# A change to a kernel

A Trainium2 kernel in raw Bass. Each change is traced through the code before it is run; then its result is given, and at the end why.

## The inputs

From the reference program:

~~~python
kernel_name = 'mk_decoder_preln_d1_seqx_r4_9ad3fe'
~~~

The reference program's inputs, by name, type and shape:

~~~text
x: float32 [16, 128, 256]
ctx_1024: float32 [16, 128, 256]
L0_attn_latent_w: float32 [256, 72]
L0_attn_latent_b: float32 [72]
L0_attn_Wd_w: float32 [16, 256, 72]
L0_attn_Wd_b: float32 [16, 72]
L0_attn_out_w: float32 [1152, 256]
L0_attn_out_b: float32 [256]
L0_xattn_w: float32 [1, 1, 256]
L0_xattn_u: float32 [1, 1, 256]
L0_ffn_router_w: float32 [8, 256]
L0_ffn_w_gate: float32 [8, 512, 256]
L0_ffn_w_up: float32 [8, 512, 256]
L0_ffn_w_down: float32 [8, 256, 512]
~~~

## The kernel

This version passes the check below. Parts that the changes do not touch are left out, as marked.

~~~python
import numpy as np
import concourse.bass as bass
from concourse import mybir
from contextlib import ExitStack
B, T, C = 16, 128, 256
H, L = 16, 72
NE, F = 8, 512
GB = 4
NG = B // GB
NU = NG * 16
EPS = 1e-5
TN = B * T
TW = 256
CAP = TN + TW
NT = (2 * TN + NE * (TW - 1)) // TW
PHASES = [-(-(2 * n - NE * (TW - 1)) // TW) for n in (TN * 3 // 4, TN * 7 // 8)] + [NT]
# ... lines 17 to 23 left out
UNITS = [(k, g, hq, b0 + b) for k, (g, hq, b0, nb) in enumerate(BLOCKS) for b in range(nb)]
LAST_UNIT = {k: n for n, (k, *_) in enumerate(UNITS)}
def phase(j):
    return sum(j >= z for z in PHASES)
def schedule():
# ... lines 29 to 69 left out
    def transposed(kind, g, b0, nb):
        for k in range(2):
            yield from tr_turn()
            emit("tx", kind, g, b0, nb, k)
# ... lines 74 to 217 left out
    def turn(n, k=1):
        for _ in range(k):
            now[0] += 1
            credit[0] = min(credit[0] + st["share"], st["share"] + 0.1)
            for i, parts_ in enumerate(beside):
# ... lines 223 to 230 left out
    def finish(n, until):
        st["rush"] = True
        while not until():
            assert any(p and p[0][0] <= n for p in beside)
            for i, parts_ in enumerate(beside):
# ... lines 236 to 242 left out
    st.update(rush=False, quick=False)
    q_steps = {}
    for k in range(1, len(BLOCKS)):
        a, b = max(0, LAST_UNIT.get(k - 2, 0)), LAST_UNIT[k - 1] - 1
        for m, j in enumerate(range(0, 4, GB // BLOCKS[k][3])):
            q_steps.setdefault(min(b, a + m), []).append((k, j))
    waiting, loaded = [], [False]
    def load_w(j, k):
        if j < NT:
            if phase(j) in planned:
                emit("lw", j, k)
# ... lines 254 to 288 left out
    st.update(quick=True, pace=PACE_TILES, share=SHARE_TILES, gap=GAP_TILES)
# ... lines 290 to 322 left out
        emit("up", j, 1)
        beside_turn(j + 3)
        split_w(j, 2)
        emit("sh", j, 1)
        beside_turn(j + 3)
        if j:
            emit("dn", j - 1)
        beside_turn(j + 3)
    emit("dn", NT - 1)
    return order
class Waits:
    def __init__(self, eng):
        self.eng, self.met = eng, {}
    def wait_ge(self, sem, value):
        if value > self.met.get(id(sem), 0):
            self.met[id(sem)] = value
            self.eng.wait_ge(sem, value)
def build(nc, x, ctxin, lw, lb, wd, wdb, ow, ob, xw, xu, rw, wf, out, xs, xd):
    fp32 = mybir.dt.float32
    f32r = mybir.dt.float32r
    i32 = mybir.dt.int32
    ALU = mybir.AluOpType
    ACT = mybir.ActivationFunctionType
    AX = mybir.AxisListType
    ORDER = schedule()
    place, total = {}, {}
# ... lines 349 to 354 stand in the diff
        return sum(s[0] == name for s in ORDER[:at])
    ctx = ExitStack()
    with ctx:
        def sb(name, shape, dt=fp32, stack=ctx):
            return stack.enter_context(nc.sbuf_tensor(name, shape, dt))
        def sem(name):
            return ctx.enter_context(nc.semaphore(name))
        X = sb("X", [128, B, C])
        XN = sb("XN", [128, GB, C])
        EX = sb("EX", [128, GB, C])
        WK = [sb(f"WK{i}", [128, GB, C]) for i in range(2)]
        arena = sb("arena", [128, 3072])
# ... lines 367 to 373 stand in the diff
        Mr = sb("Mr", [128, GB, NE], f32r)
        SL = sb("SL", [128, NG, 2, GB], i32)
        PI = sb("PI", [1, 2 * NT], i32)
        TKS = sb("TKS", [128, NG, 2, GB, 2])
        TK = sb("TK", [128, NT, 2, 2])
        with ExitStack() as s0:
# ... lines 380 to 386 stand in the diff
        KT = [sb(f"KT{i}", [L, 512], fp32, s1) for i in range(2)]
        V = [sb(f"V{i}", [128, 2, GB, L], f32r, s1) for i in range(2)]
        Vf = sb("Vf", [128, GB, L], fp32, s1)
        qT = [sb(f"qT{i}", [L, 4, 512], fp32, s1) for i in range(2)]
        Ow = sb("Ow", [L, 2, H, C], f32r, s1)
        Lw = sb("Lw", [128, 2, 2, L], f32r, s1)
        obr = sb("obr", [1, 2, C], f32r, s1)
        onr = sb("onr", [1, 128], f32r, s1)
        EB = [sb(f"EB{i}", [128, 4, 128], fp32, s1) for i in range(2)]
        PT = sb("PT", [128, 2, 512], f32r, s1)
        ZT = sb("ZT", [L, 2, 512], f32r, s1)
        maskr = sb("maskr", [128, 4, 128], f32r, s1)
        identr = sb("identr", [128, 128], f32r, s1)
        s1.close()
        xnTs = [xnTa, xnTb]
        WF = [sb(f"WF{i}", [128, 2, 3072], f32r) for i in range(2)]
        WR = [arena, sb("WR1", [128, 3072])]
        XG = [cxa[:, 512 * i:512 * i + 512].rearrange("p (a c) -> p a c", a=2) for i in range(NX)]
        GT = [sb(f"GT{i}", [128, 2, 2, TW], f32r) for i in range(2)]
        SG = [sb(f"SG{i}", [128, 512]) for i in range(2)]
        HF = [sb(f"HF{i}", [128, 512]) for i in range(2)]
        HR = [sb(f"HR{i}", [128, 2, 4, TW], f32r) for i in range(2)]
        Y = [sb(f"Y{i}", [128, 2, C]) for i in range(2)]
        P = [ctx.enter_context(nc.psum_tensor(f"P{i}", [128, 512], fp32)) for i in range(6)]
        PO = ctx.enter_context(nc.psum_tensor("PO", [128, 2, 512], fp32))
        QB, SB, PTB, YB, TR = P[0], [P[1], P[2]], P[3], P[4], P[5]
# ... lines 413 to 434 left out
        ew = piece(2)
        rwf = piece(16)
        rt = piece(14 * 32).rearrange("p (n b e) -> p n b e", n=14, e=NE)
        io = piece(32).rearrange("p (b e) -> p b e", e=NE)
        ios = piece(32).rearrange("p (b e) -> p b e", e=NE)
        obf = piece(256)
        RUN = piece(NE)
        ecap = piece(NE)
        jio = piece(NT)
        big = piece(NT * NE).rearrange("p (j e) -> p j e", e=NE)
        big2 = piece(NT * NE).rearrange("p (j e) -> p j e", e=NE)
        pl = piece(16 * NE).rearrange("p (n e) -> p n e", e=NE)
        pj = piece(8 * NT).rearrange("p (n j) -> p n j", j=NT)
        assert off[0] <= 1794
        rWd = arena[:, 0:2304].rearrange("p (k h l) -> p k h l", k=2, h=H)
        rOw = raw[:, :].rearrange("p (h c) -> p h c", h=H)
        rLw = arena[:, 2304:2304 + 2 * L].rearrange("p (k l) -> p k l", k=2)
        mf = EX[:, 0:2, :].rearrange("p a (b s) -> p (a b) s", s=128)
        ut_f = EX[:, 2, 0:128]
        pad = EX[:, 3, 0:144].rearrange("p (a c) -> p a c", c=2)
        xv = x.rearrange("b t c -> t b c")
        cv = ctxin.rearrange("b t c -> t b c")
        ov = out.rearrange("b t c -> t b c")
        outr = out.rearrange("b t c -> (b t) c")
        ep, ev, FA, FB, FC = (arena[:, 518 * i:518 * i + 517] for i in range(5))
        cu, cw = cxa[:, 1024:1536], cxa[:, 1536:2048]
        epv = ep[:, 0:516].rearrange("p (b j) -> p b j", j=129)[:, :, 1:129]
        evv = ev[:, 0:516].rearrange("p (b j) -> p b j", j=129)[:, :, 1:129]
        cuv, cwv = (a[:, 0:512].rearrange("p (b j) -> p b j", j=128) for a in (cu, cw))
        trv = TR[:, :].rearrange("p (b j) -> p b j", j=128)
        def fwd(a):
            return a[:, 0:516].rearrange("p (b j) -> p b j", j=129)[:, :, 0:128]
        def bwd(a):
            return a[:, 1:517].rearrange("p (b j) -> p b j", j=129)[:, :, 1:129]
        s_x = [sem(f"x_loaded{g}") for g in range(NG)]
        s_small, s_wd, s_ow, s_ctx = sem("small_loaded"), sem("wd_loaded"), sem("ow_loaded"), sem("ctx_loaded")
        s_fill = sem("padding_filled")
        s_cpool, s_cact, s_cdve = sem("pool_constants"), sem("act_constants"), sem("dve_constants")
# ... lines 473 to 479 stand in the diff
        s_q, s_qt = sem("queries"), sem("queries_ready")
        s_S, s_max, s_exp, s_rcp, s_prob = sem("scores"), sem("row_max"), sem("exps"), sem("row_rcp"), sem("probs")
        s_T, s_pthi, s_ptlo = sem("probs_transposed"), sem("pt_hi"), sem("pt_lo")
        s_Y, s_zthi, s_ztlo = sem("mixed"), sem("zt_hi"), sem("zt_lo")
        s_O, s_add = sem("projected"), sem("x1_added")
        s_w1, s_wexp, s_evv, s_wcu, s_wcw = sem("ctx_transposed"), sem("ek"), sem("ekv"), sem("cur_k"), sem("cur_kv")
        s_scan, s_wsum, s_wrcp, s_wb, s_wk = sem("scans"), sem("wkv_sums"), sem("wkv_rcp"), sem("wkv_transposed"), sem("wkv_ready")
        s_nr, s_sig, s_ex, s_x2p, s_x2d = sem("half_rstd"), sem("gate"), sem("gated"), sem("x2_by_pool"), sem("x2_by_dve")
        s_lg, s_lgc, s_r2, s_rexp, s_rank, s_run, s_slot, s_wgt = (sem(n) for n in (
            "logits", "logits_copied", "choices", "gate_exps", "ranks", "run_counts", "slots", "weights"))
        s_pe_, s_pr = sem("plan_experts"), sem("plan_rows")
        s_xd = [sem(f"xd_stored{i}") for i in range(5)]
        s_sc = [sem(f"slots_scattered{i}") for i in range(5)]
        s_out = [sem(f"x2_stored{i}") for i in range(5)]
        s_tk = [sem(f"tokens_loaded{i}") for i in range(4)]
        s_wf = [[sem(f"w_loaded{i}_{k}") for k in range(3)] for i in range(2)]
        s_xg = [sem(f"rows_gathered{i}") for i in range(NX)]
        s_whi, s_wlo = [sem(f"w_hi{k}") for k in range(3)], [sem(f"w_lo{k}") for k in range(3)]
        s_tg, s_gthi, s_gtlo = sem("rows_transposed"), sem("gt_hi"), sem("gt_lo")
        s_up, s_silu, s_h, s_hrhi, s_hrlo = sem("gate_up"), sem("silu"), sem("hidden"), sem("hr_hi"), sem("hr_lo")
# ... lines 500 to 507 stand in the diff
        bn_count, sig_before, heads = {}, {}, {}
        q_heads = 0
        x2_count = {"p": 0, "d": 0}
        x2_at = {}
        for at, s in enumerate(ORDER):
            name, a = s[0], s[1:]
# ... lines 514 to 520 stand in the diff
                last = (s_vf, nth(*s))
            elif name == "w1":
                last = (s_evv, nth(*s))
            elif name == "wb":
                last = (s_wk, nth(*s))
            elif name == "lgc":
                last = (s_lgc, nth(*s))
            elif name == "r3":
                last = (s_run, nth(*s))
            elif name == "q":
                q_heads += GB // BLOCKS[a[0]][3]
                heads[s] = q_heads
            elif name == "x2":
                who = "d" if a[3] else "p"
                x2_count[who] += 1
                x2_at[a[0], a[2]] = (s_x2d if a[3] else s_x2p, x2_count[who])
            elif name == "nmb":
                xn_free[a[0], a[1], a[2]] = last_xn
# ... lines 539 to 546 stand in the diff
            return 1 + max(n for n, u in enumerate(UNITS) if u[1] == g)
        def q_upto(g):
            return max(nth(*s) for s in heads if BLOCKS[s[1]][0] == g)
        def sync_program(e):
            sp = Waits(e)
            x_load = lambda g: e.dma_start(X[:, GB * g:GB * g + GB, :], xv[:, GB * g:GB * g + GB, :]).then_inc(s_x[g], 16)
            x_load(0)
            for dst, src in ((lbc[0:L, :], lb.rearrange("(l a) -> l a", a=1)),
                             (lbb, lb.rearrange("(a l) -> a l", a=1).broadcast_to([128, L])),
                             (wdb_s[0:L, :], wdb), (xws, xw), (xus, xu), (rwf, rw),
                             (obf[0:1, :], ob.rearrange("(a c) -> a c", a=1)), (rLw, lw)):
                e.dma_start(dst, src).then_inc(s_small, 16)
            e.dma_start(rWd, wd).then_inc(s_wd, 16)
            e.dma_start(rOw, ow).then_inc(s_ow, 16)
            for g in range(1, NG):
                x_load(g)
            sp.wait_ge(s_padset, 2)
            for k in range(2):
                e.dma_start(xs.rearrange("(a p r) c -> a p (r c)", a=2, p=128)[k], EX[:, 3, 0:144]).then_inc(s_fill, 16)
            sp.wait_ge(s_rowset, 1)
            e.dma_start(xd[TN:TN + 1, :], WK[0][0:1, 0, :]).then_inc(s_fill, 16)
            def load_ctx(g):
                if g == 0:
                    sp.wait_ge(s_owhi, 4)
                    sp.wait_ge(s_owlo, 4)
                else:
# ... lines 573 to 583 left out
            def load_w(j, k):
# ... lines 585 to 595 left out
                v = e.value_load(PI[0:1, j:j + 1], min_val=0, max_val=NE - 1)
                e.dma_start(WR[i][:, a:b], wf[bass.ds(v, 1), :, a:b].rearrange("a p n -> (a p) n")).then_inc(s_wf[i][k], 16)
            def load_tk(j):
# ... lines 599 to 604 left out
                v = e.value_load(PI[0:1, NT + j:NT + j + 1], min_val=0, max_val=NE * CAP - TW)
                e.dma_start(TK[:, j, :, :], xs[bass.ds(v, TW), :].rearrange("(p a) c -> p a c", a=2)).then_inc(s_tk[j % 4], 16)
            for name, *a in ORDER:
# ... lines 608 to 611 left out
                elif name == "xd":
                    store_xn(*a)
                elif name == "lw":
                    load_w(*a)
                elif name == "ltk":
                    load_tk(*a)
            sp.wait_ge(s_acc, 32 * NT)
            for i in range(5):
                sp.wait_ge(s_sc[i], SCATTERS[i])
                sp.wait_ge(s_out[i], 16)
                sp.wait_ge(s_xd[i], 16)
        def tensor_program(e):
            pe = Waits(e)
            def mm3(o, lt, rt_, start, stop, skip=False):
                for n, (a, b) in enumerate(((0, 0), (0, 1), (1, 0))):
                    r = e.matmul(o, lt(a), rt_(b), start=start and n == 0, stop=stop and n == 2, skip_group_check=skip)
                return r
            def tr_wait(*s):
                if tr_free[s]:
                    pe.wait_ge(*tr_free[s])
            def transpose_xn(kind, g, b0, nb, k):
                pe.wait_ge(s_xn, 2 * nth("xn", kind, g, b0, nb - 2))
                pe.wait_ge(s_cpool, POOLC["ident"])
                tr_wait("tx", kind, g, b0, nb, k)
                for b in range(b0, b0 + nb):
                    p = e.transpose(TR[:, 128 * b:128 * b + 128], XN[:, b, 128 * k:128 * k + 128], ident[:, :])
# ... lines 638 to 644 stand in the diff
                for k in range(2):
                    p = mm3(TR[0:L, :], lambda a: Lw[:, a, k, :], lambda a: xnT[:, a, k, :], k == 0, k == 1)
                p.then_inc(s_kt, 1)
            def values(g, h):
                xnT = xnTs[g % 2]
                if h == 0:
                    tr_wait("va", g, h)
                for b in (2 * h, 2 * h + 1):
                    for k in range(2):
                        p = mm3(TR[:, L * b:L * b + L], lambda a: xnT[:, a, k, 128 * b:128 * b + 128],
                                lambda a: Lw[:, a, k, :], k == 0, k == 1)
                p.then_inc(s_va, 1)
            def queries(k, j0, alt):
                g, hq, b0, nb = BLOCKS[k]
# ... lines 659 to 665 stand in the diff
                c = slice(128 * b0, 128 * b0 + W)
                for m, j in enumerate(range(j0, j0 + GB // nb)):
                    for k_ in range(2):
                        p = mm3(Q[0:L, W * m:W * m + W], lambda a: Wd[:, a, k_, 4 * hq + j, :], lambda a: xnT[:, a, k_, c], k_ == 0, k_ == 1)
                p.then_inc(s_q, 1)
            def scores(n):
                kb, g, hq, b = UNITS[n]
                i, S, k_ = kb % 2, SB[n % 2], KT[g % 2]
                c = 128 * (b - BLOCKS[kb][2])
                pe.wait_ge(s_cact, ACTC["mask"])
                pe.wait_ge(s_exp, 4 * (n - 1))
                e.matmul(S[:, :], identr[:, :], maskr[:, :, :].rearrange("p a b -> p (a b)"), start=True, stop=False, skip_group_check=True)
                pe.wait_ge(s_qt, q_done(kb))
                pe.wait_ge(s_kth, nth("kt", g))
                for j in range(4):
                    p = e.matmul(S[:, 128 * j:128 * j + 128], qT[i][:, j, c:c + 128], k_[:, 128 * b:128 * b + 128],
                                 start=False, stop=True, skip_group_check=True)
                p.then_inc(s_S, 1)
            def transpose_probs(n):
                pe.wait_ge(s_prob, n + 1)
                pe.wait_ge(s_ptlo, n)
                for j in range(4):
                    p = e.transpose(PTB[:, 128 * j:128 * j + 128], EB[n % 2][:, j, :], ident[:, :])
                p.then_inc(s_T, 1)
            def mix(n):
                _, g, hq, b = UNITS[n]
# ... lines 692 to 696 left out
                pe.wait_ge(s_ztlo, n)
                mm3(YB[0:L, :], lambda a: v[:, a, b, :], lambda a: PT[:, a, :], True, True).then_inc(s_Y, 1)
            def project(n):
                k, g, hq, b = UNITS[n]
                o = PO[:, b // 2, 256 * (b % 2):256 * (b % 2) + 256]
                if hq == 0:
                    pe.wait_ge(s_cdve, DVEC["ob"])
                    pe.wait_ge(s_add, before("add", ORDER.index(("O", n))))
                    for a in range(2):
                        e.matmul(o, onr[:, :], obr[:, a, :], start=a == 0 and b % 2 == 0, stop=False, skip_group_check=True)
                pe.wait_ge(s_ztlo, n + 1)
                pe.wait_ge(s_owlo, hq + 1)
                for j in range(4):
                    p = mm3(o, lambda a: ZT[:, a, 128 * j:128 * j + 128], lambda a: Ow[:, a, 4 * hq + j, :], False, j == 3, skip=True)
                p.then_inc(s_O, 1)
            def transpose_ctx(g, k):
                pe.wait_ge(s_ctx, 16 * (g + 1))
                tr_wait("w1", g, k)
                for b in range(GB):
                    p = e.transpose(TR[:, 128 * b:128 * b + 128], CX[:, b, 128 * k:128 * k + 128], ident[:, :])
                p.then_inc(s_w1, 1)
            def transpose_wkv(g, k):
                pe.wait_ge(s_wsum, 5 * nth("wa", g, k))
                tr_wait("wb", g, k)
                for b in range(GB):
                    p = e.transpose(TR[:, 128 * b:128 * b + 128], cwv[:, b, :], ident[:, :])
# ... lines 723 to 734 stand in the diff
                pe.wait_ge(s_cact, ACTC["onem"])
                tr_wait("r3", g, b0, nb)
                e.matmul(TR[:, 0:NE * nb], Utr[:, :], Mr[:, 0:nb, :].rearrange("p b e -> p (b e)"), start=True, stop=False, skip_group_check=True)
                for b in range(1, nb + 1):
                    for b_ in range(b):
                        z = b == nb and b_ == b - 1
                        p = e.matmul(TR[:, NE * b:NE * b + NE], onem[:, :], Mr[:, b_, :], start=False, stop=z, skip_group_check=True)
                p.then_inc(s_rank, 1)
            def transpose_rows(j):
                pe.wait_ge(s_xg[j % NX], 32 * (j // NX + 1))
                if j:
                    pe.wait_ge(s_gtlo, j)
                else:
                    pe.wait_ge(s_ztlo, NU)
                for k in range(2):
                    for a in range(2):
                        p = e.transpose(TG[:, 256 * k + 128 * a:256 * k + 128 * a + 128], XG[j % NX][:, a, 128 * k:128 * k + 128], ident[:, :])
                p.then_inc(s_tg, 1)
            def gate_up(j, n):
                w, x_ = WF[j % 2], GT[j % 2]
                gate = w[:, :, 0:1024].rearrange("p a (k f) -> p a k f", k=2)
                up = w[:, :, 1024:2048].rearrange("p a (k f) -> p a k f", k=2)
                u = 2 * j + n
                pe.wait_ge(s_gtlo, j + 1)
                if u < 2:
# ... lines 760 to 763 left out
                for bank, m, k0 in ((GP[n], gate, 0), (UP[n], up, 1)):
                    pe.wait_ge(s_wlo[k0], j + 1)
                    for q in range(2):
                        fc = 2 * n + q
                        for k in range(2):
                            p = mm3(bank[:, TW * q:TW * q + TW], lambda a: m[:, a, k, 128 * fc:128 * fc + 128], lambda a: x_[:, a, k, :], k == 0, k == 1)
                    p.then_inc(s_up, 1)
            def down(j):
# ... lines 772 to 778 left out
                for a_ in range(2):
                    for fc in range(4):
                        p = mm3(O[:, C * a_:C * a_ + C], lambda a: HR[j % 2][:, a, fc, 128 * a_:128 * a_ + 128], lambda a: dn[:, a, fc, :], fc == 0, fc == 3)
                p.then_inc(s_dn, 1)
            for name, *a in ORDER:
                if name == "tx":
# ... lines 785 to 788 left out
                    values(*a)
                elif name == "q":
                    queries(*a)
                elif name == "S":
                    scores(*a)
                elif name == "T":
                    transpose_probs(*a)
                elif name == "Y":
                    mix(*a)
                elif name == "O":
                    project(*a)
                elif name == "w1":
                    transpose_ctx(*a)
                elif name == "wb":
                    transpose_wkv(*a)
                elif name == "lg":
                    logits(*a)
                elif name == "r3":
                    ranks(*a)
                elif name == "tg":
                    transpose_rows(*a)
                elif name == "up":
                    gate_up(*a)
                elif name == "dn":
                    down(*a)
        def scalar_program(e):
# ... lines 815 to 821 stand in the diff
            e.activation(maskr[:, :, :], mf, ACT.Copy).then_inc(s_cact, 1)
            ac.wait_ge(s_cpool, POOLC["ut"])
            e.activation(Utr[:, :], ut_f, ACT.Copy).then_inc(s_cact, 1)
            ac.wait_ge(s_cpool, POOLC["ones"])
            e.activation(onem[:, :], XN[:, 0, 0:128], ACT.Copy).then_inc(s_cact, 1)
            e.activation(onr[:, :], XN[0:1, 0, 0:128], ACT.Copy).then_inc(s_cact, 1)
            e.activation(obr[:, 0, :], obf[0:1, :], ACT.Copy).then_inc(s_cact, 1)
            e.activation(ew, xws, ACT.Exp).then_inc(s_cact, 1)
            e.activation(xus, xus, ACT.Exp).then_inc(s_cact, 1)
            ac.wait_ge(s_wd, 16)
            e.activation(Wd[:, 0], rWd, ACT.Copy, scale=0.25).then_inc(s_cact, 1)
            def normalise(kind, g, b0, q):
                nb = 4 if kind == 1 or g < NG - 1 else 2
                mvy = (rs1[:, GB * g:GB * g + GB] if kind == 1 else rs2)
                ac.wait_ge(s_nmb, nth("nmb", kind, g, b0, nb))
                prior = xn_free[kind, g, b0]
                if prior:
                    ac.wait_ge(s_tx, nth("tx", *prior, 1))
                    if prior[0] == 3:
                        ac.wait_ge(s_xd[prior[1] + prior[2] // 2], 16)
                else:
                    ac.wait_ge(s_cact, ACTC["onr"])
                for b in (q, q + 1):
# ... lines 845 to 859 stand in the diff
                    ac.wait_ge(s_Y, last_of(g - 2))
            def copy_keys(g):
                ac.wait_ge(s_kt, nth("kt", g))
                kv_free(g)
                e.activation(KT[g % 2][:, :], TR[0:L, :], ACT.Identity, bias=lbc[0:L, :]).then_inc(s_kth, 1)
            def values_hi(g):
                ac.wait_ge(s_vf, nth("vb", g))
                kv_free(g)
                e.activation(V[g % 2][:, 0], Vf[:, :, :], ACT.Copy).then_inc(s_vhi, 1)
            def ow_hi(h):
                ac.wait_ge(s_ow, 16)
                e.activation(Ow[:, 0, 4 * h:4 * h + 4, :], rOw[:, 4 * h:4 * h + 4, :], ACT.Copy).then_inc(s_owhi, 1)
            def copy_queries(k, j0, alt):
                g, hq, b0, nb = BLOCKS[k]
                W, Q = 128 * nb, YB if alt else QB
                ac.wait_ge(s_q, nth("q", k, j0, alt))
                ac.wait_ge(s_cdve, DVEC["wdb"])
                if k >= 2:
                    ac.wait_ge(s_S, LAST_UNIT[k - 2] + 1)
                for m, j in enumerate(range(j0, j0 + GB // nb)):
                    h = 4 * hq + j
                    e.activation(qT[k % 2][:, j, 0:W], Q[0:L, W * m:W * m + W], ACT.Identity, bias=wdb_s[0:L, h:h + 1]).then_inc(s_qt, 1)
            def exps(n):
                S, i = SB[n % 2], n % 2
                ac.wait_ge(s_max, n + 1)
                ac.wait_ge(s_T, n - 1)
                for j in range(4):
                    e.activation(EB[i][:, j, :], S[:, 128 * j:128 * j + 128], ACT.Exp, bias=NM[i][:, j:j + 1], accum_out=SM[i][:, j:j + 1]).then_inc(s_exp, 1)
            def probs_hi(n):
                ac.wait_ge(s_T, n + 1)
                ac.wait_ge(s_Y, n)
                e.activation(PT[:, 0, :], PTB[:, :], ACT.Copy).then_inc(s_pthi, 1)
            def mixed_hi(n):
                ac.wait_ge(s_Y, n + 1)
                ac.wait_ge(s_O, n)
                e.activation(ZT[:, 0, :], YB[0:L, :], ACT.Copy).then_inc(s_zthi, 1)
# ... lines 896 to 903 left out
            def ctx_cur(g, k):
                ac.wait_ge(s_wexp, nth("w2", g, k))
                ac.wait_ge(s_cact, ACTC["eu"])
                e.activation(cuv, epv, ACT.Copy, scale=xus[:, k:k + 1]).then_inc(s_wcu, 1)
            def ctx_cur_v(g, k):
                ac.wait_ge(s_evv, nth("w4", g, k))
                e.activation(cwv, evv, ACT.Copy, scale=xus[:, k:k + 1]).then_inc(s_wcw, 1)
            def wkv_out(g, k):
# ... lines 912 to 915 left out
                e.activation(WK[g % 2][:, :, 128 * k:128 * k + 128], trv, ACT.Copy, scale=0.5).then_inc(s_wk, 1)
            def gate(g, b0, b):
# ... lines 918 to 920 left out
                ac.wait_ge(s_cact, ACTC["ut"])
# ... lines 922 to 930 left out
            def w_hi(j, k):
# ... lines 932 to 939 left out
                e.activation(WF[i][:, 0, a:b], WR[i][:, a:b], ACT.Copy).then_inc(s_whi[k], 1)
            def rows_hi(j):
                ac.wait_ge(s_tg, j + 1)
                ac.wait_ge(s_up, 4 * (j - 1))
                e.activation(GT[j % 2][:, 0, :, :], TG[:, :].rearrange("p (k t) -> p k t", k=2), ACT.Copy).then_inc(s_gthi, 1)
# ... lines 945 to 949 left out
            def hidden_hi(j, n):
                ac.wait_ge(s_h, 2 * j + n + 1)
                ac.wait_ge(s_dn, j - 1)
                e.activation(HR[j % 2][:, 0, 2 * n:2 * n + 2, :], HF[n][:, :].rearrange("p (f t) -> p f t", f=2), ACT.Copy).then_inc(s_hrhi, 1)
            def weigh(j):
# ... lines 955 to 958 left out
                for a_ in range(2):
                    e.activation(Y[j % 2][:, a_, :], PO[:, j % 2, C * a_:C * a_ + C], ACT.Copy, scale=TK[:, j, a_, 1:2]).then_inc(s_y, 1)
            for name, *a in ORDER:
                if name == "xn":
                    normalise(*a)
                elif name == "tx":
                    xt_hi(*a)
# ... lines 966 to 998 left out
                    hidden_hi(*a)
                elif name == "dn":
                    weigh(*a)
        def rsqrt(e, done, v, y, n, finish):
            done(e.tensor_scalar(y.bitcast(i32), v.bitcast(i32), -0.5, 1597463007.0, ALU.mult, ALU.add))
            done(e.tensor_scalar(v, v, -0.5, None, ALU.mult))
            for i in range(3):
                done(e.tensor_tensor(tt[:, 0:n], y, y, ALU.mult))
                done(e.tensor_tensor(tt[:, 0:n], tt[:, 0:n], v, ALU.mult))
                done(e.tensor_scalar(tt[:, 0:n], tt[:, 0:n], 1.5, None, ALU.add))
                r = e.tensor_tensor(y, tt[:, 0:n], y, ALU.mult)
                if i < 2:
                    done(r)
            r.then_inc(finish, 1)
        def vector_program(e):
            ve_ = Waits(e)
            own = [0]
            def mark(i):
                own[0] += 1
                i.then_inc(s_vown, 1)
                return own[0]
            def done(i):
                ve_.wait_ge(s_vown, mark(i))
            def sub_lo(o, src, hi):
                return e.tensor_tensor(o, src, hi.bitcast(fp32), ALU.subtract)
# ... lines 1024 to 1031 stand in the diff
            ve_.wait_ge(s_cpool, POOLC["iota"])
            e.tensor_copy(ios, io.bitcast(i32)).then_inc(s_cdve, 1)
            ve_.wait_ge(s_cpool, IDX)
            e.tensor_copy(ecap, pl[:, 0, :].bitcast(i32)).then_inc(s_cdve, 1)
            e.tensor_copy(jio, pj[:, 0, :].bitcast(i32)).then_inc(s_cdve, 1)
            e.tensor_copy(RUN, pl[:, 0, :].bitcast(i32)).then_inc(s_cdve, 1)
            ve_.wait_ge(s_cact, ACTC["wd"])
            flat = lambda a: a.rearrange("p k h l -> p (k h l)")
            e.scalar_tensor_tensor(out=flat(Wd[:, 1]), in0=flat(rWd), scalar=0.25, in1=flat(Wd[:, 0].bitcast(fp32)),
                                   op0=ALU.mult, op1=ALU.subtract).then_inc(s_cdve, 1)
            def bn(kind, g, b0, q):
                if kind == 1:
                    ve_.wait_ge(s_x[g], 16)
                elif kind == 2:
                    ve_.wait_ge(s_add, nth("add", g, b0, 4 if g < NG - 1 else 2))
                else:
                    ve_.wait_ge(*x2_at[g, b0 + q])
                for b in (q, q + 1):
                    e.bn_stats(st[:, b, :], X[:, GB * g + b0 + b, :]).then_inc(s_bn, 1)
            def aggregate(kind, g, b0, nb, quick):
                mv, y = (mv1[:, GB * g:GB * g + GB, :], rs1[:, GB * g:GB * g + GB]) if kind == 1 else (mv2, rs2)
                n = nth("agg", kind, g, b0, nb, quick)
                ve_.wait_ge(s_bn, 2 * nth("bn", kind, g, b0, nb - 2))
                if kind > 1:
                    ve_.wait_ge(s_xn, 2 * before("xn", ORDER.index(("agg", kind, g, b0, nb, quick))))
                for b in range(nb):
                    t = mark(e.bn_aggr(mv[:, b, :], st[:, b, :]))
                ve_.wait_ge(s_vown, t)
                ve_.wait_ge(s_rstd, n - 1)
                e.tensor_scalar(ve[:, 0:nb], mv[:, 0:nb, 1], EPS, None, ALU.add).then_inc(s_ve, 1)
                if quick:
                    ve_.wait_ge(s_ve, n)
                    rsqrt(e, done, ve[:, 0:nb], y[:, 0:nb], nb, s_rstd)
            def agg_count(kind, g, b0, nb):
                return max(v for s, v in place.items() if s[0] == "agg" and s[1:5] == (kind, g, b0, nb))
            def shift(kind, g, b0, nb):
                mv, y = (mv1[:, GB * g:GB * g + GB, :], rs1[:, GB * g:GB * g + GB]) if kind == 1 else (mv2, rs2)
                ve_.wait_ge(s_rstd, agg_count(kind, g, b0, nb))
# ... lines 1070 to 1079 stand in the diff
                e.tensor_tensor(Vf[:, :, :], TR[:, 0:GB * L].rearrange("p (b l) -> p b l", b=GB),
                                lbb.unsqueeze(1).broadcast_to([128, GB, L]), ALU.add).then_inc(s_vf, 1)
                ve_.wait_ge(s_vhi, n)
                sub_lo(V[g % 2][:, 1], Vf[:, :, :], V[g % 2][:, 0]).then_inc(s_vlo, 1)
            def ow_lo(h):
                ve_.wait_ge(s_owhi, h + 1)
                sub_lo(Ow[:, 1, 4 * h:4 * h + 4, :], rOw[:, 4 * h:4 * h + 4, :], Ow[:, 0, 4 * h:4 * h + 4, :]).then_inc(s_owlo, 1)
            def row_max(n):
                ve_.wait_ge(s_S, n + 1)
                ve_.wait_ge(s_exp, 4 * (n - 1))
                e.tensor_reduce(NM[n % 2], SB[n % 2][:, :].rearrange("p (h s) -> p h s", h=4), AX.X, ALU.max, negate=True).then_inc(s_max, 1)
            def row_rcp(n):
                ve_.wait_ge(s_exp, 4 * (n + 1))
                e.reciprocal(SM[n % 2], SM[n % 2]).then_inc(s_rcp, 1)
            def probs_lo(n):
                ve_.wait_ge(s_pthi, n + 1)
                sub_lo(PT[:, 1, :], PTB[:, :], PT[:, 0, :]).then_inc(s_ptlo, 1)
            def mixed_lo(n):
                ve_.wait_ge(s_zthi, n + 1)
                sub_lo(ZT[:, 1, :], YB[0:L, :], ZT[:, 0, :]).then_inc(s_ztlo, 1)
            def add_x1(g, b0, nb):
                v = X[:, GB * g + b0:GB * g + b0 + nb, :].rearrange("p (a b) c -> p a (b c)", b=2)
                ve_.wait_ge(s_O, 1 + max(n for n, u in enumerate(UNITS) if u[1] == g and b0 <= u[3] < b0 + nb))
                e.tensor_tensor(v, PO[:, b0 // 2:(b0 + nb) // 2, :], v, ALU.add).then_inc(s_add, 1)
            def ctx_kv(g, k):
                ve_.wait_ge(s_wexp, nth("w1", g, k))
                e.tensor_tensor(evv, trv, epv, ALU.mult).then_inc(s_evv, 1)
            def scan(g, k, i, n):
# ... lines 1108 to 1111 left out
                src, dst = (ep, ep, ev, ev)[i], (FA, FB, FC, FA)[i]
                if i % 2:
                    r = e.tensor_tensor_scan(dst[:, ::-1], D0[:, k, ::-1], src[:, ::-1], 0.0, ALU.mult, ALU.add)
                else:
                    r = e.tensor_tensor_scan(dst, D0[:, k, :], src, 0.0, ALU.mult, ALU.add)
# ... lines 1117 to 1135 left out
            def copy_logits(g, b0, nb):
                ve_.wait_ge(s_lg, nth("lg", g, b0, nb, nb - 2))
                e.tensor_copy(rt[:, 6, 0:nb, :], TR[:, NE * b0:NE * (b0 + nb)].rearrange("p (b e) -> p b e", e=NE)).then_inc(s_lgc, 1)
# ... lines 1139 to 1143 left out
            def bc(a, nb):
                return a.unsqueeze(2).broadcast_to([128, nb, NE])
            def bc2(a, nb):
                return a.unsqueeze(3).broadcast_to([128, 2, nb, NE])
            def twice(a, nb):
                return a.unsqueeze(1).broadcast_to([128, 2, nb, NE])
            def first_max(nb, sc, m, i, oh, a1, key):
                io_ = ios[:, 0:nb, :]
                done(e.tensor_reduce(m, sc, AX.X, ALU.max))
                done(e.tensor_tensor(a1, sc, bc(m, nb), ALU.is_lt))
                done(e.scalar_tensor_tensor(out=key, in0=a1, scalar=float(NE), in1=io_, op0=ALU.mult, op1=ALU.add))
                done(e.tensor_reduce(i, key, AX.X, ALU.min))
                return e.tensor_tensor(oh, io_, bc(i, nb), ALU.is_equal)
            def choose_first(g, b0, nb):
# ... lines 1158 to 1160 left out
                ve_.wait_ge(s_cdve, DVEC["run"])
# ... lines 1162 to 1173 left out
            def slots(g, b0, nb):
# ... lines 1175 to 1179 left out
                run = RUN.unsqueeze(1).broadcast_to([128, nb, NE])
# ... lines 1181 to 1183 left out
                done(e.tensor_tensor(key, TR[:, 0:NE * nb].rearrange("p (b e) -> p b e", e=NE), run, ALU.add))
                e.tensor_tensor(RUN, RUN, TR[:, NE * nb:NE * nb + NE], ALU.add).then_inc(s_run, 1)
# ... lines 1186 to 1198 left out
            def plan_counts(i):
# ... lines 1200 to 1203 left out
                done(e.scalar_tensor_tensor(out=nf, in0=RUN[0:1, :], scalar=float(TW - 1) if second else 0.0, in1=ecap[0:1, :],
# ... lines 1205 to 1211 left out
            def plan_tiles(i):
                j0, n, nf, tl, te, one, first, m, v, eid, rs, un, tmp = plan_views(i)
                second = i == 2
                cmp, sel, jb = big[0:1, 0:n, :], big2[0:1, 0:n, :], jio[0:1, 0:n]
# ... lines 1216 to 1218 left out
                if not second:
# ... lines 1220 to 1224 left out
                    done(e.tensor_tensor(first[:, 1:NE], first[:, 1:NE], m[:, 0:NE - 1], ALU.subtract))
                done(e.scalar_tensor_tensor(out=v, in0=v, scalar=float(TW), in1=ecap[0:1, :], op0=ALU.mult, op1=ALU.add))
                done(e.tensor_tensor(cmp, te.unsqueeze(1).broadcast_to([1, n, NE]), jb.unsqueeze(2).broadcast_to([1, n, NE]), ALU.is_le))
                done(e.tensor_reduce(eid, cmp, AX.X, ALU.add))
                done(e.tensor_scalar(un, eid, float(NE), None, ALU.is_ge))
                done(e.tensor_scalar(eid, eid, float(NE - 1), None, ALU.min))
                e.tensor_copy(PI[0:1, j0:j0 + n], eid).then_inc(s_pe_, 1)
                done(e.tensor_tensor(cmp, ios[0:1, 0, :].unsqueeze(1).broadcast_to([1, n, NE]), eid.unsqueeze(2).broadcast_to([1, n, NE]), ALU.is_equal))
                done(e.tensor_tensor(sel, cmp, v.unsqueeze(1).broadcast_to([1, n, NE]), ALU.mult))
                done(e.tensor_reduce(rs, sel, AX.X, ALU.add))
                done(e.scalar_tensor_tensor(out=rs, in0=jb, scalar=float(TW), in1=rs, op0=ALU.mult, op1=ALU.add))
                done(e.tensor_scalar(tmp, rs, -1.0, RUN[0:1, NE - 1:NE], ALU.mult, ALU.add))
# ... lines 1237 to 1239 left out
            def w_lo(j, k):
                i, (a, b) = j % 2, PARTS[k]
                ve_.wait_ge(s_whi[k], j + 1)
                sub_lo(WF[i][:, 1, a:b], WR[i][:, a:b], WF[i][:, 0, a:b]).then_inc(s_wlo[k], 1)
            def rows_lo(j):
                o = GT[j % 2]
                ve_.wait_ge(s_gthi, j + 1)
                sub_lo(o[:, 1, :, :], TG[:, :].rearrange("p (k t) -> p k t", k=2), o[:, 0, :, :]).then_inc(s_gtlo, 1)
# ... lines 1248 to 1253 left out
            def hidden_lo(j, n):
                r = HR[j % 2][:, :, 2 * n:2 * n + 2, :]
                ve_.wait_ge(s_hrhi, 2 * j + n + 1)
                sub_lo(r[:, 1], HF[n][:, :].rearrange("p (f t) -> p f t", f=2), r[:, 0]).then_inc(s_hrlo, 1)
            for s in ORDER:
# ... lines 1259 to 1265 left out
                elif name == "tx":
                    xt_lo(*a)
# ... lines 1268 to 1311 left out
        def gpsimd_program(e):
# ... lines 1313 to 1324 left out
            e.iota(io.bitcast(i32), pattern=[[0, GB], [1, NE]], base=0, channel_multiplier=0).then_inc(s_cpool, 1)
# ... lines 1326 to 1331 left out
            e.iota(pl[:, 0, :].bitcast(i32), pattern=[[CAP, NE]], base=0, channel_multiplier=0).then_inc(s_cpool, 1)
# ... lines 1333 to 1337 left out
            def zero_arena():
                po.wait_ge(s_cact, ACTC["wd"])
                po.wait_ge(s_cdve, DVEC["wd"])
                e.memset(arena[:, :], 0.0).then_inc(s_zero, 1)
                po.wait_ge(s_zero, 1)
                po.wait_ge(s_cact, ACTC["ew"])
                for k in range(2):
                    d = e.tensor_scalar(D0[:, k, :], arena[:, 0:517], ew[:, k:k + 1], None, ALU.add)
# ... lines 1346 to 1459 left out
def _lay(inputs):
    g = {k: np.asarray(v) for k, v in inputs.items()}
    wg = g["L0_ffn_w_gate"].transpose(0, 2, 1).reshape(NE, 2, 128, F).transpose(0, 2, 1, 3).reshape(NE, 128, 2 * F)
    wu = g["L0_ffn_w_up"].transpose(0, 2, 1).reshape(NE, 2, 128, F).transpose(0, 2, 1, 3).reshape(NE, 128, 2 * F)
    wn = g["L0_ffn_w_down"].transpose(0, 2, 1).reshape(NE, 4, 128, C).transpose(0, 2, 1, 3).reshape(NE, 128, 4 * C)
    a = {
        "x": g["x"], "ctxin": g["ctx_1024"],
        "lw": g["L0_attn_latent_w"].reshape(2, 128, L).transpose(1, 0, 2),
        "lb": g["L0_attn_latent_b"],
        "wd": g["L0_attn_Wd_w"].reshape(H, 2, 128, L).transpose(2, 1, 0, 3),
        "wdb": g["L0_attn_Wd_b"].T,
        "ow": g["L0_attn_out_w"].reshape(H, L, C).transpose(1, 0, 2),
        "ob": g["L0_attn_out_b"],
        "xw": g["L0_xattn_w"].reshape(2, 128).T,
        "xu": g["L0_xattn_u"].reshape(2, 128).T,
        "rw": g["L0_ffn_router_w"].T.reshape(2, 128, NE).transpose(1, 0, 2).reshape(128, 2 * NE),
# ... lines 1476 to 1478 left out
def kernel(**inputs):
    import concourse.bacc as bacc
    from concourse.bass_utils import run_bass_kernel_spmd as run
# ... lines 1482 to 1485 left out
    xs = nc.dram_tensor("xs", (NE * CAP, 2), mybir.dt.float32, kind="Internal").ap()
    xd = nc.dram_tensor("xd", (TN + 1, C), mybir.dt.float32, kind="Internal").ap()
    build(nc, **args, out=out, xs=xs, xd=xd)
    r = run(nc, [arrays], core_ids=[0])
    return r.results[0]["out"]
~~~

## The check

Each version is built for the chip and then run in the instruction-level simulator with its race detector on. The run must end, and the outputs must be finite and agree with the reference within bounds. A version can fail by a data race, a semaphore race, a deadlock, NaN or inf, wrong values, a read of memory that it has not written, or a refusal by the build. The simulator fills memory that was never written with NaN and refuses most reads of bytes that still belong to an earlier tile.

## Change 1, to the kernel above

~~~diff
--- before.py
+++ after.py
@@ -349,6 +349,8 @@
     for s in ORDER:
         total[s[0]] = total.get(s[0], 0) + 1
         place[s] = total[s[0]]
+    def xt_count(*s):
+        return sum(z[0] == "tx" and z[1] == s[1] and place[z] <= place[s] for z in place)
     def nth(*s):
         return place[s]
     def before(name, at):
@@ -367,7 +369,6 @@
         D0 = sb("D0", [128, 2, 517])
         ident = sb("ident", [128, 128])
         small = sb("small", [128, 1794])
-        rwr = sb("rwr", [128, 2, 2, NE], f32r)
         xnTb = sb("xnTb", [128, 2, 2, 512], f32r)
         Utr = sb("Utr", [128, 128], f32r)
         onem = sb("onem", [128, 128], f32r)
@@ -380,7 +381,8 @@
             raw = sb("raw", [L, H * C], fp32, s0)
         cxa = sb("cxa", [128, 2048])
         CX = cxa[:, 0:1024].rearrange("p (b c) -> p b c", b=GB)
-        XT3 = sb("XT3", [128, 2, 2, 512], f32r)
+        XT3 = sb("XT3", [128, 2, 512])
+        sb("rest_of_raw", [128, 1024])
         s1 = ExitStack()
         xnTa = sb("xnTa", [128, 2, 2, 512], f32r, s1)
         Wd = sb("Wd", [128, 2, 2, H, L], f32r, s1)
@@ -473,7 +475,7 @@
         s_zero, s_d0, s_padset, s_rowset = sem("arena_zeroed"), sem("d0_filled"), sem("padding_set"), sem("zero_row_set")
         s_vown, s_gown = sem("dve_own"), sem("pool_own")
         s_bn, s_ve, s_rstd, s_nmb, s_xn = sem("bn_done"), sem("var_ready"), sem("rstd_ready"), sem("shift_ready"), sem("xn_ready")
-        s_tx, s_txhi, s_txlo = sem("xn_transposed"), sem("xt_hi"), sem("xt_lo")
+        s_tx, s_txhi, s_txlo, s_xt3 = sem("xn_transposed"), sem("xt_hi"), sem("xt_lo"), sem("xt3_ready")
         s_kt, s_kth = sem("keys"), sem("keys_ready")
         s_va, s_vf, s_vhi, s_vlo = sem("values"), sem("values_biased"), sem("values_hi"), sem("values_lo")
         s_owhi, s_owlo = sem("ow_hi"), sem("ow_lo")
@@ -500,8 +502,8 @@
         s_dn, s_y, s_acc = sem("down"), sem("y_ready"), sem("y_added")
         POOLC = {n: i + 1 for i, n in enumerate(("ident", "mask", "iota", "ut", "ones"))}
         IDX = len(POOLC) + NG + 2
-        ACTC = {n: i + 1 for i, n in enumerate(("lw", "rw", "identr", "mask", "ut", "onem", "onr", "ob", "ew", "eu", "wd"))}
-        DVEC = {n: i + 1 for i, n in enumerate(("lw", "rw", "ob", "wdb", "ios", "ecap", "jio", "run", "wd"))}
+        ACTC = {n: i + 1 for i, n in enumerate(("lw", "identr", "mask", "ut", "onem", "onr", "ob", "ew", "eu", "wd"))}
+        DVEC = {n: i + 1 for i, n in enumerate(("lw", "ob", "wdb", "ios", "ecap", "jio", "run", "wd"))}
         N_SMALL = 8 * 16
         tr_free, last = {}, None
         xn_free, last_xn = {}, None
@@ -514,7 +516,7 @@
             if name in ("tx", "kt", "w1", "wb", "r3") or (name == "va" and a[1] == 0) or (name == "lg" and a[3] == 0):
                 tr_free[s] = last
             if name == "tx":
-                last = (s_txlo, nth(*s))
+                last = (s_txlo if a[0] == 1 else s_xt3, xt_count(*s))
             elif name == "kt":
                 last = (s_kth, nth(*s))
             elif name == "vb":
@@ -539,8 +541,6 @@
                 last_xn = a
             elif name == "nr":
                 sig_before[s] = before("sig", at)
-        def xt_done(kind, g, b0, nb):
-            return nth("tx", kind, g, b0, nb, 1)
         def q_done(k):
             return max(v for s, v in heads.items() if s[1] == k)
         def last_of(g):
@@ -638,7 +638,7 @@
                 p.then_inc(s_tx, 1)
             def keys(g):
                 xnT = xnTs[g % 2]
-                pe.wait_ge(s_txlo, xt_done(1, g, 0, GB))
+                pe.wait_ge(s_txlo, xt_count("tx", 1, g, 0, GB, 1))
                 pe.wait_ge(s_cact, ACTC["lw"])
                 pe.wait_ge(s_cdve, DVEC["lw"])
                 tr_wait("kt", g)
@@ -659,7 +659,7 @@
                 W, xnT, Q = 128 * nb, xnTs[g % 2], YB if alt else QB
                 pe.wait_ge(s_cact, ACTC["wd"])
                 pe.wait_ge(s_cdve, DVEC["wd"])
-                pe.wait_ge(s_txlo, xt_done(1, g, 0, GB))
+                pe.wait_ge(s_txlo, xt_count("tx", 1, g, 0, GB, 1))
                 same = [v for s, v in heads.items() if s[3] == alt and v < heads["q", k, j0, alt]]
                 if same:
                     pe.wait_ge(s_qt, max(same))
@@ -723,12 +723,11 @@
                 p.then_inc(s_wb, 1)
             def logits(g, b0, nb, q):
                 if q == 0:
-                    pe.wait_ge(s_txlo, xt_done(3, g, b0, nb))
-                    pe.wait_ge(s_cdve, DVEC["rw"])
+                    pe.wait_ge(s_xt3, xt_count("tx", 3, g, b0, nb, 1))
                     tr_wait("lg", g, b0, nb, q)
                 for b in (b0 + q, b0 + q + 1):
                     for k in range(2):
-                        p = mm3(TR[:, NE * b:NE * b + NE], lambda a: XT3[:, a, k, 128 * b:128 * b + 128], lambda a: rwr[:, a, k, :], k == 0, k == 1)
+                        p = e.matmul(TR[:, NE * b:NE * b + NE], XT3[:, k, 128 * b:128 * b + 128], rwf[:, NE * k:NE * k + NE], start=k == 0, stop=k == 1)
                 p.then_inc(s_lg, 1)
             def ranks(g, b0, nb):
                 pe.wait_ge(s_r2, nth("r2", g, b0, nb))
@@ -815,7 +814,6 @@
             ac = Waits(e)
             ac.wait_ge(s_small, N_SMALL)
             e.activation(Lw[:, 0], rLw, ACT.Copy).then_inc(s_cact, 1)
-            e.activation(rwr[:, 0], rwf.rearrange("p (k e) -> p k e", k=2), ACT.Copy).then_inc(s_cact, 1)
             ac.wait_ge(s_cpool, POOLC["ident"])
             e.activation(identr[:, :], ident[:, :], ACT.Copy).then_inc(s_cact, 1)
             ac.wait_ge(s_cpool, POOLC["mask"])
@@ -845,15 +843,16 @@
                     e.activation(XN[:, b0 + b, :], X[:, GB * g + b0 + b, :], ACT.Identity, bias=nm[:, b:b + 1], scale=mvy[:, b:b + 1]).then_inc(s_xn, 1)
             def xt_hi(kind, g, b0, nb, k):
                 c = slice(128 * b0, 128 * (b0 + nb))
-                dst = xnTs[g % 2] if kind == 1 else XT3
                 ac.wait_ge(s_tx, nth("tx", kind, g, b0, nb, k))
-                if kind == 1 and g >= 2:
-                    ac.wait_ge(s_q, q_upto(g - 2))
-                if kind == 3:
+                if kind == 1:
+                    if g >= 2:
+                        ac.wait_ge(s_q, q_upto(g - 2))
+                    e.activation(xnTs[g % 2][:, 0, k, c], TR[:, c], ACT.Copy).then_inc(s_txhi, 1)
+                else:
                     ac.wait_ge(s_lg, before("lg", ORDER.index(("tx", kind, g, b0, nb, k))))
                     ac.wait_ge(s_owhi, 4)
                     ac.wait_ge(s_owlo, 4)
-                e.activation(dst[:, 0, k, c], TR[:, c], ACT.Copy).then_inc(s_txhi, 1)
+                    e.activation(XT3[:, k, c], TR[:, c], ACT.Copy).then_inc(s_xt3, 1)
             def kv_free(g):
                 if g >= 2:
                     ac.wait_ge(s_S, last_of(g - 2))
@@ -1024,8 +1023,6 @@
             ve_.wait_ge(s_small, N_SMALL)
             ve_.wait_ge(s_cact, ACTC["lw"])
             sub_lo(Lw[:, 1], rLw, Lw[:, 0]).then_inc(s_cdve, 1)
-            ve_.wait_ge(s_cact, ACTC["rw"])
-            sub_lo(rwr[:, 1], rwf.rearrange("p (k e) -> p k e", k=2), rwr[:, 0]).then_inc(s_cdve, 1)
             ve_.wait_ge(s_cact, ACTC["ob"])
             sub_lo(obr[:, 1, :], obf[0:1, :], obr[:, 0, :]).then_inc(s_cdve, 1)
             e.tensor_scalar(wdb_s[0:L, :], wdb_s[0:L, :], 0.25, None, ALU.mult).then_inc(s_cdve, 1)
@@ -1070,10 +1067,11 @@
                 ve_.wait_ge(s_xn, 2 * before("xn", ORDER.index(("nmb", kind, g, b0, nb))))
                 e.scalar_tensor_tensor(out=nm[:, 0:nb], in0=mv[:, 0:nb, 0], scalar=-1.0, in1=y[:, 0:nb], op0=ALU.mult, op1=ALU.mult).then_inc(s_nmb, 1)
             def xt_lo(kind, g, b0, nb, k):
-                c = slice(128 * b0, 128 * (b0 + nb))
-                dst = xnTs[g % 2] if kind == 1 else XT3
-                ve_.wait_ge(s_txhi, nth("tx", kind, g, b0, nb, k))
-                sub_lo(dst[:, 1, k, c], TR[:, c], dst[:, 0, k, c]).then_inc(s_txlo, 1)
+                if kind == 1:
+                    c = slice(128 * b0, 128 * (b0 + nb))
+                    dst = xnTs[g % 2]
+                    ve_.wait_ge(s_txhi, xt_count("tx", kind, g, b0, nb, k))
+                    sub_lo(dst[:, 1, k, c], TR[:, c], dst[:, 0, k, c]).then_inc(s_txlo, 1)
             def values_lo(g):
                 n = nth("vb", g)
                 ve_.wait_ge(s_va, 2 * n)
~~~

### Trace

1. The hunks in order.
 - Helper `xt_count(*s)`, over `place`.
 - `rwr` removed (2·2·8·4 = 128 B per partition).
 - `XT3` goes from [128,2,2,512] f32r to [128,2,512] fp32, with a filler `rest_of_raw` [128,1024].
 - New semaphore `s_xt3`.
 - "rw" removed from `ACTC` and `DVEC`.
 - The `tr_free` entry for "tx" chooses `s_txlo` or `s_xt3`.
 - `xt_done` removed.
 - `keys` and `queries` wait for `xt_count(...)` on `s_txlo`.
 - `logits` waits for `s_xt3` and does one fp32 matmul per k, from `XT3` and `rwf` into `TR`.
 - The ACT and DVE setup instructions for `rwr` removed.
 - `xt_hi` splits by kind; `xt_lo` acts only for kind 1.

2. Does the filler keep later tensors off live bytes of `raw`? `raw` is [L, 4096] fp32, 16384 B per partition, released when `s0` closes. Before: `cxa` 8192 + `XT3` 2·2·512·4 = 8192, total 16384. After: 8192 + 2·512·4 = 4096 + 1024·4 = 4096, again 16384. `xnTa` and `Wd`, which are first written before `rOw` has been read, start at or past the end of `raw`. Nothing accesses the filler. Removing `rwr` shifts later bases by 128 B and preserves element alignment. Space use falls.

3. Can `XT3` be written while `rOw` is still read? The kind-3 branch keeps `ac.wait_ge(s_owhi, 4)` and `ac.wait_ge(s_owlo, 4)` before the activation. The four `ow_hi` and four `ow_lo` calls are the readers of `rOw`; each `ow_hi` waits for `s_ow` at 16, so the DMA write is covered too. Closed.

4. Constant counters. ACT increments of `s_cact`: Lw, identr, maskr, Utr, onem, onr, obr, ew, xus, Wd, which is 10. The new list is lw, identr, mask, ut, onem, onr, ob, ew, eu, wd, also 10 and in that order. DVE increments of `s_cdve`: Lw lo, obr lo, wdb, ios, ecap, jio, RUN, Wd lo, which is 8. The list is lw, ob, wdb, ios, ecap, jio, run, wd. Equal. The printed uses of key "rw" were the DVE wait and the wait in `logits`; both are gone. The left-out lines cannot be checked for that key.

5. `xt_count` by hand. `place[s]` is the ordinal of s among its own name. For a "tx" key the sum takes keys of the same kind with ordinal at most that of s. If the order were tx1(g0,k0), tx1(g0,k1), tx3(k0), tx1(g1,k0), tx3(k1), the kind-1 counts are 1, 2, 3 and the kind-3 counts are 1, 2. The last "tx" of a kind gets that kind's total. `place` is complete before the `tr_free` loop starts, so calls during that loop see every key.

6. Is there a kind-2 "tx", which would increment `s_xt3` while `xt_count` counted only kind 3? `aggregate` and `bn` know kind 2. The old `xt_hi` would have put such a transpose in `XT3` with no wait on the logits reading it, and the only printed consumers of transposed data are `keys`, `values` and `queries` (kind 1) and `logits` (kind 3). The calls to `transposed` are left out, so the kinds cannot be listed directly; the printed code gives no consumer for a kind-2 transpose. No failure follows from the printed lines.

7. Producers against waits for kind 1. ACT increments `s_txhi` only in the kind-1 branch. DVE waits with `ve_.wait_ge(s_txhi, xt_count("tx", kind, g, b0, nb, k))` and increments `s_txlo` once. PE in `keys` waits for `xt_count("tx", 1, g, 0, GB, 1)`: 2 for g = 0 if each group is transposed whole, and 8 for g = 3. The key is the one `xt_done(1, g, 0, GB)` used, so it exists. Each semaphore has one incrementing engine in program order. `xt_hi` still waits for `s_tx` by the all-kinds ordinal, and `s_tx` still rises for every kind.

8. Kind 3: ACT copies `TR[:, c]` into `XT3[:, k, c]` and increments `s_xt3`; PE waits for the k = 1 count. ScalarE is strict FIFO and the increment is attached to the activation, so k = 0 is also complete. Overwriting `XT3` still waits for `s_lg` at the number of earlier "lg" entries, and each increment hangs on the last matmul of its turn. The Trainium skill (TensorE page) says matmuls complete in program order, so all earlier reads have ended.

9. Is `TR` released early, now that DVE no longer reads it for kind 3? The only reader of a kind-3 transpose is the ACT copy, and `last` is `(s_xt3, xt_count(*s))`. The next user, whether "tx" with k = 1, "lg" with q = 0, "w1" or another, meets it through `tr_wait`. Could an older DVE reader of `TR` escape, since `s_txlo` used to imply DVE progress? The kind-3 transpose itself first executed `tr_wait` for the previous owner, so PE had already waited for, say, `s_evv`, `s_lgc` or `s_run`. Later PE instructions inherit that. No pair in the bank is left unordered, a PSUM collision included.

10. Did anything else lean on DVE progress implied by `s_lg`? `exps` waits for `s_max` and `s_T`. `ctx_cur_v` waits for `s_evv`. `transpose_wkv` waits for `s_wsum`, and `wkv_out` produces `s_wk` after that transpose, so reuse of `cu` and `cw` has its own chain. `normalise` waits for `s_nmb` and the earlier `s_tx`. `shift` protects `nm` through `s_xn`. None needs the removed kind-3 `s_txlo`. The waits in `w_hi` are left out.

11. Who writes `rwf` before PE first reads it? The sync DMA `(rwf, rw)` increments `s_small`. PE has no direct wait for it. ACT executes `ac.wait_ge(s_small, N_SMALL)` with 128 as its first wait; eight DMAs of 16 give exactly 128, so all have landed. Every later ACT instruction, including the one incrementing `s_xt3`, follows, and PE waits for that. The chain is DMA, ACT, PE. No printed line writes `rwf` afterwards: it is its own `piece(16)` of `small`, and `zero_arena` writes only `arena` and `D0`.

12. Legality of `e.matmul(TR[:, NE*b:NE*b+NE], XT3[:, k, 128*b:...], rwf[:, NE*k:NE*k+NE], ...)`. Stationary is [128,128] fp32, moving is [128,8] fp32, output is [128,8] fp32 in one bank; `scores` also uses plain fp32 operands. For b = 0 columns are 0:8; for b = 3 they are 24:32. `rw` is laid out as (p, k, e), so `NE*k` picks the right half. Both operands start at partition 0.

13. Accumulation flags: k = 0 has start, k = 1 has stop. Each group closes before the next opens. The Trainium skill (PSUM page) says `first_mm` clears bits and not data, so finished columns for b = 0 survive the start for b = 1. The old code had the same boundaries through `mm3`.

14. Values: fp32·fp32 replaces hi·hi + hi·lo + lo·hi, which was missing the lo·lo term. The logits should be no less accurate, so no choice of expert should flip from it. Semaphores: one more fits.

15. Weighing. No race, bad count, illegal operand or overlap remains on the printed lines. The residual risk is a left-out line that uses a removed key or the old counts. The riskiest new access is PE's read of `rwf` without its own DMA wait; it closes through `ac.wait_ge(s_small, N_SMALL)` followed by `pe.wait_ge(s_xt3, ...)`. The forecast is that this version passes.

Verdict before the run: it passes the check (chance of passing: 90 in 100).

### Result

The version passed the check. It also gave the right result on a Trainium2 chip.

## Why change 1 passed

A near version failed with a data race:

~~~text
RaceCondition: Single-core race (core 0)
WRITE(xnTa) without proper synchronization with prior op WRITE(raw) that updates ow_loaded to 16, but this WRITE only waited on ow_loaded >= 0. The prior op is SDMA packets on HWDGE queue of SP (qSPDynamicHW) engines 0,1,2,3,4,5,6,7,8,9,10,11 (#10 on engine 0).
Prior Instruction I-62 :  SP DMACopy out=[dt.float32@raw_set:[[4096, 72], [1, 4096]]] in=[dt.float32@ow_set:[[4096, 72], [1, 4096]]] queue=qSPDynamicHW mode=Copy oob_is_err=True cce_op=AluOpType.bypass single_packet=False ant_dge_precooked=True  update:S[ow_loaded]+=16
[cut]
~~~

From that version to this one:

~~~diff
--- before.py
+++ after.py
@@ -383,4 +383,5 @@
         CX = cxa[:, 0:1024].rearrange("p (b c) -> p b c", b=GB)
         XT3 = sb("XT3", [128, 2, 512])
+        sb("rest_of_raw", [128, 1024])
         s1 = ExitStack()
         xnTa = sb("xnTa", [128, 2, 2, 512], f32r, s1)
~~~

The place most easily broken is the address space that `raw` leaves behind. `raw` is `[L, H * C]` fp32, 16384 B per partition, and its scope `s0` closes before `cxa` is allocated. `cxa` takes 8192 B. The old `XT3` took the other 8192 B; the new one takes 2·512·4 = 4096 B. The line `sb("rest_of_raw", [128, 1024])` adds 4096 B, so `xnTa` again starts past the end of `raw`.

That matters because the first group's write to `xnTa` waits for nothing on `s_ow`: `xt_hi` for kind 1 waits only for `s_tx` (and for `s_q` when g >= 2). What does lie on `raw`'s bytes has its own guards: `XT3` has `ac.wait_ge(s_owhi, 4)` and `ac.wait_ge(s_owlo, 4)`, and `load_ctx(0)` has the same two waits.

The near version differs only by lacking the filler. Its message reports `WRITE(xnTa)` against the DMA's `WRITE(raw)`, with "only waited on ow_loaded >= 0". Without the filler `xnTa` begins 4096 B earlier, inside `raw`. The rule, that a write over reused bytes must be ordered after the DMA that filled them, comes from the message; the overlap comes from the code's allocation order.

The trace in hindsight. The forecast was right. Step 2 decided it: it added up 8192 + 4096 + 4096 = 16384 and saw that `xnTa` and `Wd` start at or past the end of `raw`; only `xnTa` needs the filler for that, since `Wd` comes 8192 B after it. The near version's race confirms that sum. Step 3 covers `XT3`, which does stay on `raw`.

The recounts hold: 10 `s_cact` and 8 `s_cdve` increments, 8·16 = 128 for `s_small`, 8 kind-1 transposes by g = 3.

Step 15 named the `rwf` read as the riskiest access. It closes, but the near version shows the allocation was the more fragile place.

Steps 4, 6 and 10 left doubts on unprinted lines: other uses of key "rw", a kind-2 "tx", the waits of `w_hi`. The pass settles that none breaks this build.

To carry over. When a tensor that stands on a released tensor's bytes shrinks, recompute where every later tensor starts, and check that each one now inside those bytes waits for the old tensor's DMA and readers.
